# A change to a kernel

A Trainium2 kernel in Tile for eight cores. Each change is traced through the code before it is run; then its result is given, and at the end why.

## The inputs

From the reference program:

~~~python
kernel_name = 'mk_conv_seq_d2_conv_nchw512_r2_0c22c0'
~~~

The reference program's inputs, by name, type and shape, before any split over the cores:

~~~text
x: bfloat16 [4, 256, 32, 32]
L0_conv_Wb: bfloat16 [256, 256]
L0_conv_Wc: bfloat16 [256, 256]
L0_conv_Wd: bfloat16 [256, 256]
L0_conv_gamma: bfloat16 [1]
L1_conv_gamma: bfloat16 [256]
L1_conv_beta: bfloat16 [256]
L1_conv_wq: bfloat16 [256, 256]
L1_conv_bq: bfloat16 [256]
L1_conv_wk: bfloat16 [256, 256]
L1_conv_bk: bfloat16 [256]
L1_conv_wv: bfloat16 [256, 256]
L1_conv_bv: bfloat16 [256]
L1_conv_wp: bfloat16 [256, 256]
L1_conv_bp: bfloat16 [256]
~~~

## The kernel

This version passes the check below.

~~~python
import contextlib
from concourse import bass, mybir
from concourse.libnrt import (
    PhysicalAddress,
    get_dma_mask_from_physical,
    logical_to_physical_core_id,
)
BF = mybir.dt.bfloat16
F32 = mybir.dt.float32
I32 = mybir.dt.int32
ACT = mybir.ActivationFunctionType
ALU = mybir.AluOpType
AX = mybir.AxisListType
ET = mybir.EngineType
P = 128
GROUPS = [list(range(8))]
CHUNKS = [(0, 128), (128, 128), (256, 128), (384, 128)]
NORM2_MAX = 480.0
RECIP_MIN, RECIP_MAX = 1e-30, 1e24
def input_shard_spec():
    return {"x": (("core_a", "core_b"), None, None, None)}
def _phys(arm, rank):
    lg = arm.logical - arm.logical % 8 + rank
    return logical_to_physical_core_id(lg, arm.node_id_4)
def _route(arm, rank):
    ph = _phys(arm, rank)
    pa = PhysicalAddress.from_phys(ph, node_id=arm.node_id_4)
    mask = get_dma_mask_from_physical(arm.pa.phys, pa.phys)
    return dict(pid=pa.pnc, routing_id=pa.rid, dma_engine_mask=mask)
def _incs(arm, ranks):
    return sum(
        bin(get_dma_mask_from_physical(_phys(arm, r), arm.pa.phys)).count("1")
        for r in ranks
    )
def kernel(tc, ins, outs):
    nc = tc.nc
    x, out = ins["x"], outs[0]
    pe, act, dve, pool = nc.tensor, nc.scalar, nc.vector, nc.gpsimd
    Exp = ACT.Exp
    xv = x[0].rearrange("(t p) h w -> p t (h w)", p=P)
    ov = out[:, :, :, :].rearrange("b (t p) h w -> b p t (h w)", p=P)
    with contextlib.ExitStack() as es:
        cst = es.enter_context(tc.tile_pool(name="cst", bufs=1))
        big = es.enter_context(tc.tile_pool(name="big", bufs=1))
        wk = es.enter_context(tc.tile_pool(name="wk", bufs=2))
        sm = es.enter_context(tc.tile_pool(name="sm", bufs=4))
        psb = es.enter_context(
            tc.tile_pool(name="psb", bufs=2, space=bass.MemoryType.PSUM)
        )
        psm = es.enter_context(
            tc.tile_pool(name="psm", bufs=4, space=bass.MemoryType.PSUM)
        )
        def mm(*a, **k):
            k.setdefault("skip_group_check", True)
            return pe.matmul(*a, **k)
        st_p = cst.tile([P, 4], F32, name="st_p")
        dTp = big.tile([P, 4, 257], BF, name="dTp")
        kp = big.tile([P, 2, 512], BF, name="kp")
        vp = big.tile([P, 4, 4, 65], BF, name="vp")
        fl8 = cst.tile([1, 8, 1], F32, name="fl8")
        gats = [
            [big.tile([P, 2, 2, 2, w], BF, name="gat%d%d" % (c, sd)) for sd in range(2)]
            for c, (n0, w) in enumerate(CHUNKS)
        ]
        fx1p = big.tile([P, 2, 512], BF, name="fx1p")
        fgat = big.tile([P, 8, 1024], BF, name="fgat")
        def wload(name, eng):
            t = big.tile([P, 2, 256], BF, name="n_" + name)
            eng.dma_start(
                out=t[:], in_=ins[name][:, :].rearrange("(t p) c -> p t c", p=P)
            )
            return t
        wb = wload("L0_conv_Wb", act)
        wc = wload("L0_conv_Wc", act)
        wd = wload("L0_conv_Wd", act)
        act.preload_act_table_set("natural_log_exp_and_others")
        half = nc.sync.partition_id() % 2
        xq = big.tile([P, 2, 512], BF, name="xq")
        xp = big.tile([P, 2, 512], BF, name="xp")
        def xload(t, c, peer):
            n0, w = CHUNKS[c]
            at = nc.sync.snap(2 * n0 + w - half * w if peer else half * w + 2 * n0)
            nc.sync.dma_start(out=t[:, :, n0 : n0 + w], in_=xv[:, :, bass.ds(at, w)])
        xload(xq, 0, False)
        for c in range(1, len(CHUNKS)):
            xload(xq, c, False)
        for c in range(len(CHUNKS)):
            xload(xp, c, True)
        wq = wload("L1_conv_wq", nc.sync)
        wkk = wload("L1_conv_wk", nc.sync)
        wv = wload("L1_conv_wv", nc.sync)
        wp = wload("L1_conv_wp", nc.sync)
        with contextlib.ExitStack() as es2:
            cc = es2.enter_context(
                tc.collective(
                    replica_groups=GROUPS,
                    shared_outs=[st_p[:], dTp[:], kp[:], vp[:], fl8[:], fx1p[:], fgat[:]]
                    + [g[:] for gg in gats for g in gg],
                    sems=6 + 2 * len(CHUNKS),
                )
            )
            es3 = es2.enter_context(contextlib.ExitStack())
            es3.enter_context(
                tc.manual_schedule(engines={ET.PE, ET.Activation, ET.DVE, ET.Pool})
            )
            s_st, s_k0, s_k1, s_v0, s_fl, s_dT = cc.sems[:6]
            s_g = cc.sems[6:]
            wz = cst.tile([P, 512], BF, name="wz")
            dve.memset(wz[:], 0.0)
            avg = cst.tile([P, P], F32, name="avg")
            dve.memset(avg[:], 1.0 / P)
            ident = cst.tile([P, P], BF, name="ident")
            pool.memset(ident[:], 1.0)
            pool.affine_select(
                out=ident[:], in_=ident[:], compare_op=ALU.is_equal, fill=0.0, base=0,
                pattern=[[-1, P]], channel_multiplier=1,
            )
            g0b = cst.tile([P, 1], BF, name="g0b")
            pool.dma_start(
                out=g0b[:], in_=ins["L0_conv_gamma"][:].partition_broadcast(P)
            )
            dT = big.tile([P, 4, 257], BF, name="dT")
            pool.memset(dT[:, :, 256:257], 1.0)
            grp = cst.tile([P, 16, 8], F32, name="grp")
            pool.memset(grp[:], 1.0 / 8192)
            pool.affine_select(
                out=grp[:], in_=grp[:], compare_op=ALU.is_ge, fill=0.0, base=0,
                pattern=[[-8, 16], [0, 8]], channel_multiplier=1,
            )
            pool.affine_select(
                out=grp[:], in_=grp[:], compare_op=ALU.is_ge, fill=0.0, base=7,
                pattern=[[8, 16], [0, 8]], channel_multiplier=-1,
            )
            vrow = cst.tile([12, P], BF, name="vrow")
            for i, n in enumerate(["gamma", "beta", "bq", "bk", "bv", "bp"]):
                pool.dma_start(
                    out=vrow[2 * i : 2 * i + 2, :],
                    in_=ins["L1_conv_" + n][:].rearrange("(t p) -> t p", p=P),
                )
            ind = cst.tile([P, 2, 1], BF, name="ind")
            pool.memset(ind[:], 0.0)
            pool.memset(ind[0:64, 0:1, :], 1.0)
            pool.memset(ind[64:128, 1:2, :], 1.0)
            oneb = cst.tile([P, 1], BF, name="oneb")
            pool.memset(oneb[:], 1.0)
            eps = cst.tile([P, 1], F32, name="eps")
            pool.memset(eps[:], 1e-5)
            ones = cst.tile([P, 1], F32, name="ones")
            pool.memset(ones[:], 1.0)
            v = big.tile([P, 4, 4, 65], BF, name="v")
            pool.memset(v[:, :, :, 64:65], 1.0)
            def spin(n):
                wps = psm.tile([P, 512], F32, name="wps", tag="m")
                for i in range(4 * n):
                    mm(wps[:, 0:P], wz[:, 0:P], wz[:, 0:P], start=True, stop=True)
            spin(6)
            def send_peer(dst, src, sem):
                for arm in tc.SwitchCoreId([ET.Pool], n=256):
                    cc.remote_dma(
                        dst, src, remote_sem=sem, **_route(arm, (arm.logical % 8) ^ 1)
                    )
            def copy(eng, o, i):
                (act.copy if eng is act else dve.tensor_copy)(out=o, in_=i)
            def wtrans(w, name, eng):
                ps = psm.tile([P, 2, 256], BF, name="ps_wt", tag="m")
                for ot in range(2):
                    for ct in range(2):
                        pe.transpose(
                            ps[:, ct, ot * P : (ot + 1) * P],
                            w[:, ot, ct * P : (ct + 1) * P],
                            ident[:],
                        )
                t = big.tile([P, 2, 256], BF, name="t_" + name)
                if eng is None:
                    return t, ps
                copy(eng, t[:], ps[:])
                return t
            a_sb = big.tile([P, 2, 256], BF, name="a_sb")
            for ct in range(2):
                aps = psm.tile([P, 256], F32, name="aps", tag="m")
                for ot in range(2):
                    mm(
                        aps[:], wb[:, ot, ct * P : (ct + 1) * P], wc[:, ot, :],
                        start=(ot == 0), stop=(ot == 1),
                    )
                copy((dve, act)[ct], a_sb[:, ct, :], aps[:])
            z = big.tile([P, 2, 512], BF, name="z")
            def Z(hf, ea, eb):
                n = slice(256 * hf, 256 * hf + 256)
                zps = [psm.tile([P, 256], F32, name="zp", tag="m") for mt in range(2)]
                for ct in range(2):
                    for mt in range(2):
                        mm(
                            zps[mt][:], a_sb[:, ct, mt * P : (mt + 1) * P], xq[:, ct, n],
                            start=(ct == 0), stop=(ct == 1),
                        )
                for mt in range(2):
                    copy((ea, eb)[mt], z[:, mt, n], zps[mt][:])
            g0 = cst.tile([P, 1], F32, name="g0")
            dps = psm.tile([P, 2, 256], BF, name="dps", tag="m")
            wdT = big.tile([P, 2, 256], BF, name="wdT")
            def WDT():
                for ot in range(2):
                    for ct in range(2):
                        pe.transpose(
                            dps[:, ct, ot * P : (ot + 1) * P],
                            wd[:, ot, ct * P : (ct + 1) * P], ident[:],
                        )
            def WDT2():
                act.activation(out=wdT[:], in_=dps[:], func=ACT.Copy, scale=g0[:])
            def DT(jp, eng):
                dp = psm.tile([P, 2, 256], F32, name="dp", tag="m")
                for jj in range(2):
                    j = 2 * jp + jj
                    for ct in range(2):
                        mm(
                            dp[:, jj, :], xq[:, ct, j * P : (j + 1) * P], wdT[:, ct, :],
                            start=(ct == 0), stop=(ct == 1),
                        )
                copy(eng, dT[:, 2 * jp : 2 * jp + 2, 0:256], dp[:])
            x1 = big.tile([P, 2, 512], BF, name="x1")
            junk = big.tile([P, 2, P], BF, name="junk")
            sta = cst.tile([P, 4, 4], F32, name="sta")
            shift = cst.tile([P, 1], F32, name="shift")
            rs4 = cst.tile([P, 4], F32, name="rs4")
            ex, accL, ats, xas = {}, {}, {}, {}
            def FIRST():
                sh = psm.tile([P, P], F32, name="sh", tag="m")
                sp = psb.tile([P, 4, 256], F32, name="sp", tag="b")
                nmx = cst.tile([P, 1], F32, name="nmx0")
                def m1(ct):
                    mm(sh[:], xq[:, ct, 0:P], z[:, ct, 0:P], start=(ct == 0), stop=(ct == 1))
                def ms(j, ct):
                    mm(
                        sp[:, j, :], xq[:, ct, j * P : (j + 1) * P], z[:, ct, 0:256],
                        start=(ct == 0), stop=(ct == 1),
                    )
                m1(0)
                ms(0, 0)
                m1(1)
                ms(0, 1)
                dve.reduce_max(out=nmx[:], in_=sh[:], axis=AX.X, negate=True)
                for j in (1, 2):
                    ms(j, 0)
                    ms(j, 1)
                sh2 = psm.tile([P, 1], F32, name="sh2", tag="m")
                mm(sh2[:], avg[:], nmx[:], start=True, stop=True)
                dve.tensor_copy(out=shift[:], in_=sh2[:])
                ms(3, 0)
                ms(3, 1)
                e = ex[0] = wk.tile([P, 1024], BF, name="ex")
                act.activation(
                    out=e[:], in_=sp[:].rearrange("p a b -> p (a b)"), func=Exp, bias=shift[:]
                )
            def L0S(s):
                e = ex[s] = wk.tile([P, 1024], BF, name="ex")
                sp = psb.tile([P, 1024], F32, name="sp", tag="b")
                for j in range(8 if s > 1 else 4):
                    xk = (xq, xp)[j // 4 if s > 1 else 1]
                    w = 128 if s > 1 else 256
                    n0 = s * P if s > 1 else 0
                    for ct in range(2):
                        mm(
                            sp[:, j * w : (j + 1) * w], xk[:, ct, j % 4 * P : (j % 4 + 1) * P],
                            z[:, ct, n0 : n0 + w], start=(ct == 0), stop=(ct == 1),
                        )
                act.activation(out=e[:], in_=sp[:], func=Exp, bias=shift[:])
            def L0PVT(i, mid=None):
                accL[i] = psm.tile([P, 257], F32, name="accL", tag="m")
                for j in range(8):
                    mm(
                        accL[i][:, 0:257], ex[i][:, j * P : (j + 1) * P],
                        (dT, dTp)[j // 4][:, j % 4, :], start=(j == 0), stop=(j == 7),
                    )
                    if mid and j == 5:
                        mid()
            def L0PV(s):
                hf, m0 = s // 2, 4 * (s % 2)
                d = (dT, dTp)[s % 2]
                for ii in range(2):
                    i = 2 * hf + ii
                    if m0 == 0:
                        accL[i] = psm.tile([P, 257], F32, name="accL", tag="m")
                    for jj in range(4):
                        mm(
                            accL[i][:], ex[s][:, 256 * jj + ii * P : 256 * jj + (ii + 1) * P],
                            d[:, jj, :], start=(m0 + jj == 0), stop=(m0 + jj == 7),
                        )
            def L0N2(i):
                dve.reciprocal(out=rs4[:, i : i + 1], in_=accL[i][:, 256:257])
                at = ats[i] = wk.tile([P, 256], BF, name="at")
                for ct in range(2):
                    act.activation(
                        out=at[:, ct * P : (ct + 1) * P], in_=accL[i][:, ct * P : (ct + 1) * P],
                        func=ACT.Copy, scale=rs4[:, i : i + 1],
                    )
            def L0N(i, eng):
                dve.reciprocal(out=rs4[:, i : i + 1], in_=accL[i][:, 256:257])
                at = ats[i] = wk.tile([P, 256], BF, name="at")
                if eng is act:
                    act.activation(
                        out=at[:], in_=accL[i][:, 0:256], func=ACT.Copy,
                        scale=rs4[:, i : i + 1],
                    )
                else:
                    dve.tensor_scalar(
                        out=at[:], in0=accL[i][:, 0:256], scalar1=rs4[:, i : i + 1],
                        scalar2=None, op0=ALU.mult,
                    )
            def L0T(i):
                n = slice(i * P, (i + 1) * P)
                tp = psm.tile([P, 2, P], BF, name="tpx", tag="m")
                for ct in range(2):
                    pe.transpose(tp[:, ct, :], ats[i][:, ct * P : (ct + 1) * P], ident[:])
                for ct in range(2):
                    dve.scalar_tensor_tensor(
                        out=x1[:, ct, n], in0=tp[:, ct, :], scalar=1.0, in1=xq[:, ct, n],
                        op0=ALU.mult, op1=ALU.add, accum_out=sta[:, ct, i : i + 1],
                    )
                for ct in range(2):
                    act.activation(
                        out=junk[:, ct, :], in_=x1[:, ct, n], func=ACT.Square,
                        accum_out=sta[:, 2 + ct, i : i + 1],
                    )
            def L0X(i, pl, tag):
                n = slice(i * P, (i + 1) * P)
                xas[i] = []
                for ct in range(2):
                    xa = pl.tile([P, P], F32, name="xa", tag=tag)
                    mm(xa[:], ident[:], xq[:, ct, n], start=True, stop=False)
                    xas[i].append(xa)
            def L0A(i, ct):
                xa = xas[i][ct]
                mm(xa[:], ats[i][:, ct * P : (ct + 1) * P], ident[:], start=False, stop=True)
                act.activation(
                    out=junk[:, ct, :], in_=xa[:], func=ACT.Square,
                    accum_out=sta[:, 2 + ct, i : i + 1],
                )
            def L0E(i):
                n = slice(i * P, (i + 1) * P)
                for ct in range(2):
                    if i == 3:
                        dve.tensor_copy(out=x1[:, ct, n], in_=xas[i][ct][:])
                    else:
                        dve.tensor_scalar(
                            out=x1[:, ct, n], in0=xas[i][ct][:], scalar1=1.0, scalar2=0.0,
                            op0=ALU.mult, op1=ALU.add, accum_out=sta[:, ct, i : i + 1],
                        )
            def L0SUM():
                for ct in range(2):
                    mm(
                        accL[2][:, ct : ct + 1], ats[3][:, ct * P : (ct + 1) * P], oneb[:],
                        start=True, stop=True,
                    )
                dve.tensor_tensor(
                    out=sta[:, 0:2, 3], in0=accL[2][:, 0:2], in1=xsum[:], op=ALU.add
                )
            WDT()
            dve.tensor_copy(out=g0[:], in_=g0b[:])
            WDT2()
            Z(0, dve, act)
            DT(0, act)
            FIRST()
            DT(1, dve)
            Z(1, act, act)
            send_peer(
                dTp[:].rearrange("p a b -> p (a b)"), dT[:].rearrange("p a b -> p (a b)"), s_dT
            )
            cc.wait_inc(s_dT, 16, acquire=[dTp[:]])
            L0S(1)
            L0PV(0)
            xsum = cst.tile([P, 2], F32, name="xsum")
            dve.tensor_reduce(out=xsum[:], in_=xq[:, :, 384:512], axis=AX.X, op=ALU.add)
            L0S(2)
            L0PV(1)
            L0N(0, dve)
            L0N(1, dve)
            L0S(3)
            L0T(0)
            L0T(1)
            L0PVT(2)
            L0N(2, dve)
            L0X(2, psm, "m")
            L0PVT(3, lambda: (L0A(2, 0), L0A(2, 1)))
            L0N2(3)
            L0E(2)
            L0X(3, psb, "b")
            L0A(3, 0)
            L0A(3, 1)
            L0SUM()
            st_o = cst.tile([P, 4], F32, name="st_o")
            dve.tensor_reduce(out=st_o[:], in_=sta[:], axis=AX.X, op=ALU.add)
            send_peer(st_p[:], st_o[:], s_st)
            vps = psm.tile([P, 12], BF, name="vps", tag="m")
            pe.transpose(vps[:], vrow[:], ident[:12, :12])
            vec = cst.tile([P, 6, 2], F32, name="vec")
            dve.tensor_copy(out=vec[:].rearrange("p a b -> p (a b)"), in_=vps[:])
            GA, BE, BQ, BK, BV, BP = range(6)
            vecb = cst.tile([P, 6, 2], BF, name="vecb")
            dve.tensor_copy(
                out=vecb[:].rearrange("p a b -> p (a b)"),
                in_=vec[:].rearrange("p a b -> p (a b)"),
            )
            xg = big.tile([P, 2, 512], BF, name="xg")
            def XG(lo):
                for ct in range(2):
                    dve.tensor_scalar(
                        out=xg[:, ct, lo : lo + 256], in0=x1[:, ct, lo : lo + 256],
                        scalar1=vec[:, GA, ct : ct + 1], scalar2=None, op0=ALU.mult,
                    )
            L0E(3)
            wqT = wtrans(wq, "wq", act)
            wkT = wtrans(wkk, "wk", act)
            wvT = wtrans(wv, "wv", act)
            XG(0)
            XG(256)
            gps = psm.tile([P, 4], F32, name="gps", tag="m")
            grp2 = grp[:].rearrange("p a b -> p (a b)")
            mm(gps[:], grp2, st_o[:], start=True, stop=False)
            spin(2)
            cc.wait_inc(s_st, 16, acquire=[st_p[:]])
            mm(gps[:], grp2, st_p[:], start=False, stop=True)
            nvar = cst.tile([P, 2], F32, name="nvar")
            for ct in range(2):
                dve.tensor_scalar(
                    out=nvar[:, ct : ct + 1], in0=gps[:, ct : ct + 1],
                    scalar1=gps[:, ct : ct + 1], scalar2=gps[:, 2 + ct : 3 + ct],
                    op0=ALU.mult, op1=ALU.subtract,
                )
            mg = cst.tile([P, 2], F32, name="mg")
            dve.tensor_tensor(out=mg[:], in0=gps[:, 0:2], in1=vec[:, GA, :], op=ALU.mult)
            hn = big.tile([P, 2, 512], BF, name="hn")
            xc = big.tile([P, 2, 256], BF, name="xc")
            for ct in range(2):
                dve.tensor_scalar(
                    out=xc[:, ct, :], in0=xg[:, ct, 0:256], scalar1=mg[:, ct : ct + 1],
                    scalar2=None, op0=ALU.subtract,
                )
            lnv = cst.tile([P, 2], F32, name="lnv")
            act.activation(out=lnv[:], in_=nvar[:], func=ACT.Ln, bias=eps[:], scale=-1.0)
            rstd = cst.tile([P, 2], F32, name="rstd")
            act.activation(out=rstd[:], in_=lnv[:], func=Exp, scale=-0.5)
            bps = psm.tile([P, 3, 2], F32, name="bps", tag="m")
            bias = cst.tile([P, 4, 2], F32, name="bias")
            for s, w in ((0, wqT), (1, wkT), (2, wvT)):
                for ot in range(2):
                    for ct in range(2):
                        mm(
                            bps[:, s, ot : ot + 1], w[:, ct, ot * P : (ot + 1) * P],
                            vecb[:, BE, ct : ct + 1],
                            start=(s == 0 and ot == 0 and ct == 0), stop=True,
                        )
            dve.tensor_tensor(
                out=bias[:, 0:3, :], in0=bps[:, 0:3, :], in1=vec[:, BQ : BV + 1, :], op=ALU.add
            )
            bvb = cst.tile([P, 2], BF, name="bvb")
            wpT = wtrans(wp, "wp", act)
            spin(2)
            for ct in range(2):
                dve.tensor_scalar(
                    out=hn[:, ct, 0:256], in0=xc[:, ct, :], scalar1=rstd[:, ct : ct + 1],
                    scalar2=None, op0=ALU.mult,
                )
            for ct in range(2):
                dve.tensor_scalar(
                    out=hn[:, ct, 256:512], in0=xg[:, ct, 256:512], scalar1=mg[:, ct : ct + 1],
                    scalar2=rstd[:, ct : ct + 1], op0=ALU.subtract, op1=ALU.mult,
                )
            q = big.tile([P, 2, 512], BF, name="q")
            k = big.tile([P, 2, 512], BF, name="k")
            def proj(dst, w, b, hp, eng, lo=0, hi=512):
                pq = psm.tile([P, 512], F32, name="pq", tag="m")
                for ct in range(2):
                    mm(
                        pq[:, lo:hi], w[:, ct, hp * P : (hp + 1) * P], hn[:, ct, lo:hi],
                        start=(ct == 0), stop=(ct == 1),
                    )
                bb = bias[:, b, hp : hp + 1]
                if eng is act:
                    act.activation(
                        out=dst[:, hp, lo:hi], in_=pq[:, lo:hi], func=ACT.Identity, bias=bb
                    )
                else:
                    dve.tensor_scalar(
                        out=dst[:, hp, lo:hi], in0=pq[:, lo:hi], scalar1=bb, scalar2=None,
                        op0=ALU.add,
                    )
            def vproj(jp):
                pv = psm.tile([P, 2, 256], F32, name="pv", tag="m")
                for jj in range(2):
                    j = 2 * jp + jj
                    for ct in range(2):
                        mm(
                            pv[:, jj, :], hn[:, ct, j * P : (j + 1) * P], wvT[:, ct, :],
                            start=(ct == 0), stop=(ct == 1),
                        )
                dve.tensor_copy(
                    out=v[:, 2 * jp : 2 * jp + 2, :, 0:64],
                    in_=pv[:].rearrange("p a (h d) -> p a h d", h=4),
                )
            NC = len(CHUNKS)
            steps = [(0, 256, hp, 0, j0, 2) for hp in range(2) for j0 in (0, 2)]
            steps += [(n0, 128, hp, 1, 0, 4) for n0 in (0, 128) for hp in range(2)]
            steps += [(256, 128, hp, side, 0, 4) for side in range(2) for hp in range(2)]
            steps += [(384, 128, hp, side, 0, 4) for hp in range(2) for side in range(2)]
            pts = {}
            def S(t):
                n0, w, hp, side, j0, nj = steps[t]
                sp = psb.tile([P, 2, nj, w], F32, name="sp2", tag="b")
                ks = (k, kp)[side]
                for jj in range(nj):
                    j = j0 + jj
                    for h in range(2):
                        mm(
                            sp[:, h, jj, :],
                            ks[64 * h : 64 * h + 64, hp, j * P : (j + 1) * P],
                            q[64 * h : 64 * h + 64, hp, n0 : n0 + w],
                            start=True, stop=True,
                        )
                pt = pts[t] = wk.tile([P, 2, nj, w], BF, name="pt", tag="pt", bufs=7)
                act.activation(out=pt[:], in_=sp[:], func=Exp, scale=0.125)
            def acc_of(t, i):
                n0, w, hp, side, j0, nj = steps[t]
                c = n0 // P + i
                return c, hp if c == NC - 1 else 0
            users = {}
            for t, st in enumerate(steps):
                for i in range(st[1] // P):
                    users.setdefault(acc_of(t, i), []).append(t)
            accs = {}
            def PV(t):
                n0, w, hp, side, j0, nj = steps[t]
                vs = (v, vp)[side]
                for i in range(w // P):
                    key = acc_of(t, i)
                    split = key[0] == NC - 1
                    first, last = users[key][0] == t, users[key][-1] == t
                    if first:
                        accs[key] = psm.tile(
                            [P, 2 if split else 4, 65], F32, name="acc", tag="m"
                        )
                    for jj in range(nj):
                        for h in range(2):
                            mm(
                                accs[key][:, h if split else 2 * hp + h, :],
                                pts[t][:, h, jj, i * P : (i + 1) * P],
                                vs[:, j0 + jj, 2 * hp + h, :],
                                start=(first and jj == 0 and h == 0),
                                stop=(last and jj == nj - 1 and h == 1),
                            )
            at2s, ans = {}, {}
            def NORM(c, g=0):
                acc = accs[c, g]
                nh = 2 if c == NC - 1 else 4
                rc = sm.tile([P, nh, 1], F32, name="rc%d" % nh)
                dve.reciprocal(out=rc[:], in_=acc[:, :, 64:65])
                an = ans[c, g] = wk.tile([P, nh, 64], BF, name="an%d" % nh)
                dve.tensor_tensor(
                    out=an[:], in0=acc[:, :, 0:64],
                    in1=rc[:].to_broadcast([P, nh, 64]), op=ALU.mult,
                )
            def TR(c, g=0, eng=dve):
                an = ans[c, g][:].rearrange("p h d -> p (h d)")
                nt_ = 1 if c == NC - 1 else 2
                tp2 = psm.tile([P, nt_, P], BF, name="tp2", tag="m")
                for ct in range(nt_):
                    pe.transpose(tp2[:, ct, :], an[:, ct * P : (ct + 1) * P], ident[:])
                at2s[c, g] = wk.tile([P, nt_, P], BF, name="at2_%d" % nt_)
                copy(eng, at2s[c, g][:], tp2[:])
            def rsc(c):
                return gats[c][0][:, 0, :, 0, :]
            def PROJ(c, eng=dve):
                n0, w = CHUNKS[c]
                pr = psm.tile([P, 2, w], F32, name="pr", tag="m")
                for ot in range(2):
                    if eng is act:
                        mm(
                            pr[:, ot, :], ident[:], x1[:, ot, n0 : n0 + w],
                            start=(ot == 0), stop=False,
                        )
                    for ct in range(2):
                        mm(
                            pr[:, ot, :], wpT[:, ct, ot * P : (ot + 1) * P],
                            at2s[c, 0][:, ct, :],
                            start=(ot == 0 and ct == 0 and eng is dve), stop=(ct == 1),
                        )
                for ot in range(2):
                    if eng is act:
                        act.activation(
                            out=rsc(c)[:, ot, :], in_=pr[:, ot, :], func=ACT.Identity,
                            bias=bias[:, 3, ot : ot + 1],
                        )
                    else:
                        dve.scalar_tensor_tensor(
                            out=rsc(c)[:, ot, :], in0=pr[:, ot, :],
                            scalar=bias[:, 3, ot : ot + 1], in1=x1[:, ot, n0 : n0 + w],
                            op0=ALU.add, op1=ALU.add,
                        )
            prl = {}
            def PROJL(part):
                c = NC - 1
                n0, w = CHUNKS[c]
                for ot in range(2):
                    if part == 0:
                        prl[ot] = psb.tile([P, P], F32, name="prl", tag="b")
                        mm(
                            prl[ot][:], ident[:], x1[:, ot, n0 : n0 + w],
                            start=True, stop=False,
                        )
                    mm(
                        prl[ot][:], wpT[:, part, ot * P : (ot + 1) * P],
                        at2s[c, part][:, 0, :], start=False, stop=(part == 1),
                    )
                if part == 1:
                    act.activation(
                        out=rsc(c)[:, 0, :], in_=prl[0][:], func=ACT.Identity,
                        bias=bias[:, 3, 0:1],
                    )
                    dve.tensor_scalar(
                        out=rsc(c)[:, 1, :], in0=prl[1][:], scalar1=bias[:, 3, 1:2],
                        scalar2=None, op0=ALU.add,
                    )
            def SEND(c, sa, sb):
                n0, w = CHUNKS[c]
                lastc = c == NC - 1
                engs = [ET.Pool] + ([ET.SP] if c else []) + ([ET.Activation] if lastc else [])
                for arm in tc.SwitchCoreId(engs, n=256):
                    rank = arm.logical % 8
                    if rank:
                        for t in range(2):
                            cc.remote_dma(
                                gats[c][rank // 4][:, rank // 2 % 2, t, rank % 2, :],
                                rsc(c)[:, t, :],
                                remote_sem=(sa, sb)[rank // 4], **_route(arm, 0),
                            )
                    else:
                        sides = ((0, sa, pool), (1, sb, pool))
                        if c == 1:
                            sides = ((0, sa, nc.sync), (1, sb, nc.sync))
                        if c == 2:
                            sides = ((0, sa, nc.sync), (1, sb, pool))
                        if lastc:
                            sides = ((1, sb, nc.sync), (0, sa, act))
                        for sd, sem, eng in sides:
                            g = gats[c][sd]
                            cc.wait_inc(
                                sem, 2 * _incs(arm, range(4 * sd + 1 - sd, 4 * sd + 4)),
                                acquire=[g[:]] if sd else [g[:, 0, :, 1, :], g[:, 1]],
                            )
                            for b in range(2):
                                eng.dma_start(
                                    out=ov[2 * sd + b][:, :, 2 * n0 : 2 * (n0 + w)],
                                    in_=g[:, b].rearrange("p t g n -> p t (g n)"),
                                )
            def check_scores():
                nps = psm.tile([P, 16, 2], F32, name="nps", tag="m")
                for a in range(2):
                    for hp in range(2):
                        for i in range(4):
                            mm(
                                nps[:, 8 * a + 4 * hp + i, :],
                                sq[:, a, hp, i * P : (i + 1) * P],
                                ind[:].rearrange("p a b -> p (a b)"),
                                start=(a == 0 and hp == 0 and i == 0), stop=True,
                            )
                okt = cst.tile([P, 32], F32, name="okt")
                cnt = cst.tile([P, 2], F32, name="cnt")
                dve.tensor_scalar(
                    out=okt[:], in0=nps[:].rearrange("p a b -> p (a b)"),
                    scalar1=NORM2_MAX, scalar2=0.0, op0=ALU.is_le, op1=ALU.add,
                    accum_out=cnt[:, 0:1],
                )
                cl = cst.tile([P, 4], F32, name="cl")
                dve.tensor_scalar(
                    out=cl[:], in0=rs4[:], scalar1=RECIP_MIN, scalar2=RECIP_MAX,
                    op0=ALU.max, op1=ALU.min,
                )
                ok4 = cst.tile([P, 4], F32, name="ok4")
                dve.scalar_tensor_tensor(
                    out=ok4[:], in0=cl[:], scalar=1.0, in1=rs4[:],
                    op0=ALU.mult, op1=ALU.is_equal, accum_out=cnt[:, 1:2],
                )
                return cnt
            def bias_p():
                bpp = psm.tile([P, 2], F32, name="bpp", tag="m")
                dve.tensor_copy(out=bvb[:], in_=bias[:, 2, :])
                for ot in range(2):
                    for ct in range(2):
                        mm(
                            bpp[:, ot : ot + 1], wpT[:, ct, ot * P : (ot + 1) * P],
                            bvb[:, ct : ct + 1], start=(ot == 0 and ct == 0), stop=True,
                        )
                dve.tensor_tensor(
                    out=bias[:, 3, :], in0=bpp[:], in1=vec[:, BP, :], op=ALU.add
                )
            def soft_rows(sp, scale):
                nm = sm.tile([P, 1], F32, name="f_nm")
                dve.reduce_max(out=nm[:], in_=sp[:], axis=AX.X, negate=True)
                nms = sm.tile([P, 1], F32, name="f_nms")
                dve.tensor_scalar(
                    out=nms[:], in0=nm[:], scalar1=scale, scalar2=None, op0=ALU.mult
                )
                pb = wk.tile([P, 1024], BF, name="f_pb")
                act.activation(out=pb[:], in_=sp[:], func=Exp, bias=nms[:], scale=scale)
                tp = psm.tile([P, 8, P], BF, name="f_tp", tag="m")
                for j in range(8):
                    pe.transpose(tp[:, j, :], pb[:, j * P : (j + 1) * P], ident[:])
                pT = wk.tile([P, 8, P], BF, name="f_pT")
                dve.tensor_copy(out=pT[:], in_=tp[:])
                return pT
            def turn(dst, src):
                tp = psm.tile([P, 2, P], BF, name="f_t2", tag="m")
                for ct in range(2):
                    pe.transpose(tp[:, ct, :], src[:, ct * P : (ct + 1) * P], ident[:])
                dve.tensor_copy(out=dst, in_=tp[:])
            def exact():
                fx1 = big.tile([P, 2, 512], BF, name="f_x1")
                with tc.For_i(0, 512, P) as i:
                    n = bass.ds(i, P)
                    sp = psb.tile([P, 1024], F32, name="f_sp", tag="b")
                    for mh, xk in ((0, xq), (1, xp)):
                        for ct in range(2):
                            mm(
                                sp[:, mh * 512 : (mh + 1) * 512], z[:, ct, n], xk[:, ct, :],
                                start=(ct == 0), stop=(ct == 1),
                            )
                    pT = soft_rows(sp, 1.0)
                    up = psm.tile([P, 257], F32, name="f_up", tag="m")
                    for j in range(8):
                        mm(
                            up[:], pT[:, j, :], (dT, dTp)[j // 4][:, j % 4, :],
                            start=(j == 0), stop=(j == 7),
                        )
                    rs = sm.tile([P, 1], F32, name="f_rs")
                    dve.reciprocal(out=rs[:], in_=up[:, 256:257])
                    at = wk.tile([P, 256], BF, name="f_at")
                    dve.tensor_scalar(
                        out=at[:], in0=up[:, 0:256], scalar1=rs[:], scalar2=None, op0=ALU.mult
                    )
                    a2 = wk.tile([P, 2, P], BF, name="f_a2")
                    turn(a2[:], at)
                    dve.tensor_tensor(out=fx1[:, :, n], in0=a2[:], in1=xq[:, :, n], op=ALU.add)
                send_peer(fx1p[:], fx1[:], s_st)
                cc.wait_inc(s_st, 16, acquire=[fx1p[:]])
                st = cst.tile([P, 2, 2, 6], F32, name="f_st")
                mv = cst.tile([P, 2, 2], F32, name="f_mv")
                for ct in range(2):
                    for hf, src in ((0, fx1), (1, fx1p)):
                        dve.bn_stats(out=st[:, ct, hf, :], in_=src[:, ct, :])
                    dve.bn_aggr(
                        out=mv[:, ct, :], in_=st[:, ct, :, :].rearrange("p a b -> p (a b)")
                    )
                m2 = cst.tile([P, 2], F32, name="f_m2")
                dve.tensor_tensor(out=m2[:], in0=mv[:, :, 0], in1=mv[:, :, 0], op=ALU.mult)
                dve.tensor_tensor(out=mv[:, :, 1], in0=mv[:, :, 1], in1=m2[:], op=ALU.add)
                gp = psm.tile([P, 2, 2], F32, name="f_gp", tag="m")
                mm(
                    gp[:].rearrange("p a b -> p (a b)"), grp2,
                    mv[:].rearrange("p a b -> p (a b)"), start=True, stop=True,
                )
                gm = cst.tile([P, 2, 2], F32, name="f_gm")
                dve.tensor_scalar(
                    out=gm[:], in0=gp[:], scalar1=1024.0, scalar2=None, op0=ALU.mult
                )
                var = cst.tile([P, 2], F32, name="f_var")
                dve.tensor_tensor(out=var[:], in0=gm[:, :, 0], in1=gm[:, :, 0], op=ALU.mult)
                dve.tensor_tensor(out=var[:], in0=gm[:, :, 1], in1=var[:], op=ALU.subtract)
                ln = cst.tile([P, 2], F32, name="f_ln")
                act.activation(out=ln[:], in_=var[:], func=ACT.Ln, bias=eps[:])
                ga = cst.tile([P, 2], F32, name="f_ga")
                act.activation(out=ga[:], in_=ln[:], func=Exp, scale=-0.5)
                dve.tensor_tensor(out=ga[:], in0=ga[:], in1=vec[:, GA, :], op=ALU.mult)
                fh = big.tile([P, 2, 2, 512], BF, name="f_h")
                for hf, src in ((0, fx1), (1, fx1p)):
                    for ct in range(2):
                        dve.tensor_scalar(
                            out=fh[:, hf, ct, :], in0=src[:, ct, :],
                            scalar1=gm[:, ct, 0:1], scalar2=ga[:, ct : ct + 1],
                            op0=ALU.subtract, op1=ALU.mult,
                        )
                fq = big.tile([P, 2, 512], BF, name="f_q")
                fk = big.tile([P, 2, 2, 512], BF, name="f_k")
                fv = big.tile([P, 8, 4, 65], BF, name="f_v")
                pool.memset(fv[:, :, :, 64:65], 1.0)
                for hp in range(2):
                    for dst, w, b, hf in (
                        (fq[:, hp, :], wqT, 0, 0), (fk[:, hp, 0, :], wkT, 1, 0),
                        (fk[:, hp, 1, :], wkT, 1, 1),
                    ):
                        pq = psm.tile([P, 512], F32, name="f_pq", tag="m")
                        for ct in range(2):
                            mm(
                                pq[:], w[:, ct, hp * P : (hp + 1) * P], fh[:, hf, ct, :],
                                start=(ct == 0), stop=(ct == 1),
                            )
                        dve.tensor_scalar(
                            out=dst, in0=pq[:], scalar1=bias[:, b, hp : hp + 1],
                            scalar2=None, op0=ALU.add,
                        )
                for j in range(8):
                    pv = psm.tile([P, 256], F32, name="f_pv", tag="m")
                    for ct in range(2):
                        mm(
                            pv[:], fh[:, j // 4, ct, j % 4 * P : (j % 4 + 1) * P],
                            wvT[:, ct, :], start=(ct == 0), stop=(ct == 1),
                        )
                    dve.tensor_copy(
                        out=fv[:, j, :, 0:64], in_=pv[:].rearrange("p (h d) -> p h d", h=4)
                    )
                res = big.tile([P, 2, 512], BF, name="f_res")
                qz = big.tile([P, 2, P], BF, name="f_qz")
                dve.memset(qz[:], 0.0)
                with tc.For_i(0, 512, P) as i:
                    n = bass.ds(i, P)
                    a2 = wk.tile([P, 2, P], BF, name="f_a3")
                    with tc.For_i(0, 2) as hp:
                        hs = bass.ds(hp, 1)
                        op = psm.tile([P, 2, 65], F32, name="f_op", tag="m")
                        for h in range(2):
                            hr = slice(64 * h, 64 * h + 64)
                            sp = psb.tile([P, 1024], F32, name="f_sp", tag="b")
                            dve.tensor_copy(out=qz[hr, h, :], in_=fq[hr, hs, n])
                            for hf in range(2):
                                mm(
                                    sp[:, hf * 512 : (hf + 1) * 512], qz[:, h, :],
                                    fk[:, hs, hf, :], start=True, stop=True,
                                )
                            pT = soft_rows(sp, 0.125)
                            for j in range(8):
                                mm(
                                    op[:, h, :], pT[:, j, :], fv[:, j, bass.ds(2 * hp + h, 1), :],
                                    start=(h == 0 and j == 0), stop=(j == 7),
                                )
                        rc = sm.tile([P, 2, 1], F32, name="f_rc")
                        dve.reciprocal(out=rc[:], in_=op[:, :, 64:65])
                        an = wk.tile([P, 2, 64], BF, name="f_an")
                        dve.tensor_tensor(
                            out=an[:], in0=op[:, :, 0:64], in1=rc[:].to_broadcast([P, 2, 64]),
                            op=ALU.mult,
                        )
                        tp = psm.tile([P, P], BF, name="f_t3", tag="m")
                        pe.transpose(tp[:], an[:].rearrange("p h d -> p (h d)"), ident[:])
                        dve.tensor_copy(out=a2[:, hs, :], in_=tp[:])
                    pr = psm.tile([P, 2, P], F32, name="f_pr", tag="m")
                    for ot in range(2):
                        for ct in range(2):
                            mm(
                                pr[:, ot, :], wpT[:, ct, ot * P : (ot + 1) * P], a2[:, ct, :],
                                start=(ot == 0 and ct == 0), stop=(ct == 1),
                            )
                    for ot in range(2):
                        dve.scalar_tensor_tensor(
                            out=res[:, ot, n], in0=pr[:, ot, :], scalar=bias[:, 3, ot : ot + 1],
                            in1=fx1[:, ot, n], op0=ALU.add, op1=ALU.add,
                        )
                for arm in tc.SwitchCoreId([ET.Pool], n=256):
                    rank = arm.logical % 8
                    if rank:
                        cc.remote_dma(
                            fgat[:, rank, :], res[:].rearrange("p t n -> p (t n)"),
                            remote_sem=s_v0, **_route(arm, 0),
                        )
                    else:
                        cc.wait_inc(s_v0, _incs(arm, range(1, 8)), acquire=[fgat[:]])
                        for r in range(8):
                            src = res[:] if r == 0 else fgat[:, r, :].rearrange(
                                "p (t n) -> p t n", t=2
                            )
                            for n0, w in CHUNKS:
                                a = 2 * n0 + r % 2 * w
                                pool.dma_start(
                                    out=ov[r // 2][:, :, a : a + w], in_=src[:, :, n0 : n0 + w]
                                )
            pqk = [psm.tile([P, 256], F32, name="pqk", tag="m") for i in range(2)]
            for ct in range(2):
                for i, w in ((0, wqT), (1, wkT)):
                    mm(
                        pqk[i][:], w[:, ct, 0:P], hn[:, ct, 0:256],
                        start=(ct == 0), stop=(ct == 1),
                    )
            act.activation(
                out=q[:, 0, 0:256], in_=pqk[0][:], func=ACT.Identity, bias=bias[:, 0, 0:1]
            )
            dve.tensor_scalar(
                out=k[:, 0, 0:256], in0=pqk[1][:], scalar1=bias[:, 1, 0:1], scalar2=None,
                op0=ALU.add,
            )
            proj(k, wkT, 1, 0, dve, 256, 512)
            send_peer(kp[:, 0, :], k[:, 0, :], s_k0)
            proj(q, wqT, 0, 1, dve, 0, 256)
            S(0)
            S(1)
            proj(k, wkT, 1, 1, dve, 0, 256)
            proj(k, wkT, 1, 1, dve, 256, 512)
            send_peer(kp[:, 1, :], k[:, 1, :], s_k1)
            S(2)
            vproj(0)
            S(3)
            vproj(1)
            send_peer(
                vp[:].rearrange("p a h d -> p (a h d)"),
                v[:].rearrange("p a h d -> p (a h d)"), s_v0,
            )
            cc.wait_inc(s_k0, 16, acquire=[kp[:, 0, :]])
            cc.wait_inc(s_k1, 16, acquire=[kp[:, 1, :]])
            cc.wait_inc(s_v0, 16, acquire=[vp[:]])
            S(4)
            PV(0)
            S(5)
            PV(1)
            sq = big.tile([P, 2, 2, 512], BF, name="sq")
            dve.tensor_tensor(out=sq[:, 1], in0=k[:], in1=k[:], op=ALU.mult)
            proj(q, wqT, 0, 0, dve, 256, 512)
            S(6)
            PV(2)
            proj(q, wqT, 0, 1, dve, 256, 512)
            S(7)
            PV(3)
            bias_p()
            S(8)
            PV(4)
            S(9)
            PV(5)
            NORM(0)
            S(10)
            PV(6)
            S(11)
            TR(0)
            PV(7)
            NORM(1)
            S(12)
            PROJ(0)
            SEND(0, s_g[0], s_g[1])
            PV(8)
            S(13)
            TR(1)
            PV(9)
            dve.tensor_tensor(out=sq[:, 0], in0=q[:], in1=q[:], op=ALU.mult)
            S(14)
            PROJ(1)
            SEND(1, s_g[2], s_g[3])
            PV(10)
            S(15)
            PV(11)
            NORM(2)
            PV(12)
            PV(13)
            NORM(3, 0)
            PV(14)
            TR(2)
            PV(15)
            NORM(3, 1)
            TR(3, 0, act)
            PROJ(2, act)
            SEND(2, s_g[4], s_g[5])
            PROJL(0)
            TR(3, 1)
            PROJL(1)
            SEND(3, s_g[6], s_g[7])
            cnt = check_scores()
            cps = psm.tile([1, 1], F32, name="cps", tag="m")
            mm(cps[:], cnt[:, 0:1], ones[:], start=True, stop=False)
            mm(cps[:], cnt[:, 1:2], ones[:], start=False, stop=True)
            fl = cst.tile([1, 1], F32, name="fl")
            dve.tensor_copy(out=fl[:], in_=cps[:])
            cc.remote_dma_broadcast_einops(
                fl8[:], fl[:], remote_sem=s_fl, repeat="R p f -> S p R f"
            )
            cc.wait_inc(s_fl, 16, acquire=[fl8[:]])
            tot = cst.tile([1, 1], F32, name="tot")
            dve.tensor_reduce(
                out=tot[:], in_=fl8[:].rearrange("p a b -> p (a b)"), axis=AX.X, op=ALU.add
            )
            bad = cst.tile([1, 1], I32, name="bad")
            dve.tensor_scalar(
                out=bad[:], in0=tot[:], scalar1=float(8 * P * 36), scalar2=None,
                op0=ALU.not_equal,
            )
            es3.close()
            flag = nc.values_load(
                bad[0:1, 0:1], min_val=0,
                max_val=1,
            )
            with tc.If(flag > 0):
                exact()
~~~

## The check

Each version is built for the chip and then run in the instruction-level simulator with its race detector on. The run must end, and the outputs must be finite and agree with the reference within bounds. A version can fail by a data race, a semaphore race, a deadlock, NaN or inf, wrong values, a read of memory that it has not written, or a refusal by the build. The simulator fills memory that was never written with NaN and refuses most reads of bytes that still belong to an earlier tile. Tile gives a tile its slot at its first write; tiles of one tag take their slots in the order in which the code first writes them, while other ready work may be reordered; a deadlock over slots is found when the kernel is built. The race detector takes semaphore waits and drains, with what follows from them, as order. Queue order serves between TensorE's matmuls and transposes, except in the row-tile case below; on another engine it does not order a compute instruction's write after an earlier compute instruction's read, whatever the distance. It also counts as data races, when nothing orders them, two engines on one PSUM bank and 32-partition quadrant, reads included; two matmuls from different row tiles of one tiling mode into one bank and quadrant; and two Pool instructions in which different Q7 cores both read or both write the same 16 partitions, the cores being counted from each operand's start partition. A wait on an engine's compute instruction covers its earlier compute instructions. Most reads of SBUF or PSUM bytes last written under another tensor's name are refused, padding included.

## Change 1, to the kernel above

~~~diff
--- before.py
+++ after.py
@@ -623,28 +623,24 @@
             def SEND(c, sa, sb):
                 n0, w = CHUNKS[c]
                 lastc = c == NC - 1
-                engs = [ET.Pool] + ([ET.SP] if c else []) + ([ET.Activation] if lastc else [])
+                engs = [ET.Pool, ET.SP] + ([ET.Activation] if lastc else [])
                 for arm in tc.SwitchCoreId(engs, n=256):
                     rank = arm.logical % 8
                     if rank:
-                        for t in range(2):
+                        for t in [0, 1] if lastc else [slice(0, 2)]:
                             cc.remote_dma(
                                 gats[c][rank // 4][:, rank // 2 % 2, t, rank % 2, :],
                                 rsc(c)[:, t, :],
                                 remote_sem=(sa, sb)[rank // 4], **_route(arm, 0),
                             )
                     else:
-                        sides = ((0, sa, pool), (1, sb, pool))
-                        if c == 1:
-                            sides = ((0, sa, nc.sync), (1, sb, nc.sync))
-                        if c == 2:
-                            sides = ((0, sa, nc.sync), (1, sb, pool))
+                        sides = ((0, sa, nc.sync), (1, sb, nc.sync))
                         if lastc:
                             sides = ((1, sb, nc.sync), (0, sa, act))
                         for sd, sem, eng in sides:
                             g = gats[c][sd]
                             cc.wait_inc(
-                                sem, 2 * _incs(arm, range(4 * sd + 1 - sd, 4 * sd + 4)),
+                                sem, (1 + lastc) * _incs(arm, range(4 * sd + 1 - sd, 4 * sd + 4)),
                                 acquire=[g[:]] if sd else [g[:, 0, :, 1, :], g[:, 1]],
                             )
                             for b in range(2):
~~~

### Trace

1. The diff, hunk by hunk.
 - `engs`: SP now joins the core switch for chunk 0. Chunks 1, 2 and 3 already had it.
 - Send loop: for c = 0, 1, 2, two `remote_dma` calls over `t` become one with `slice(0, 2)`. Chunk 3 keeps two.
 - `sides`: for c = 0 both waits and stores move from Pool to SP. For c = 2, side 1 moves from Pool to SP. Chunks 1 and 3 are unchanged.
 - `wait_inc`: the factor 2 becomes `1 + lastc`. This touches `s_g[0..7]` and `gats`.

2. Shapes of the merged transfer. A `gats[c][sd]` tile is `[P, 2, 2, 2, w]`, ordered b, t, g, n, and every w is 128. For rank 5 the destination is `gats[c][1][:, 0, 0:2, 1, :]`, which is [128, 2, 128]. In elements, t steps by 2·128 = 256 and n by 1. The source `rsc(c)[:, 0:2, :]` comes from `gats[c][0][:, 0, :, 0, :]`, also [128, 2, 128] with t step 256. Both are BF and the partition is dim 0 only, so no later dim steps a partition. Each run is 256 bytes, as before. The operand is a legal three-level pattern.

3. Could the merged destination cover bytes of another rank? Rank 1 writes sd 0, b 0, g 1; rank 2 writes b 1, g 0; rank 3 writes b 1, g 1. Rank 4 writes sd 1, b 0, g 0, and rank 7 writes b 1, g 1. The slot sd 0, b 0, g 0 is rank 0's own `rsc`. All eight slots are distinct, and t 0 and 1 both belong to the same rank. No overlap exists.

4. Do the semaphore counts still match? `_incs` sums the set bits of the route mask, which is what one `remote_dma` adds. For c = 0, side 0 waits for `1 * _incs` over `range(1, 4)`, and ranks 1, 2, 3 each send once on `sa`. Side 1 uses `range(4, 8)`, and ranks 4 to 7 each send once on `sb`. c = 1 and c = 2 follow the same sums. For c = 3, `lastc` is True, so the factor is 2, against the list `[0, 1]` with two sends each. A too-low count would release early and a too-high one would hang; neither arises. The exact path's `_incs(arm, range(1, 8))` with one send per rank is consistent with one increment set per transfer.

5. Is the whole source ready at the merged send? `PROJ(0)` and `PROJ(1)` write both `ot` halves on DVE before `SEND`, and `PROJ(2, act)` writes both on ACT. The single transfer reads both halves as a tracked operand, so it depends on both writers. Nothing overwrites `rsc` later.

6. Rank 0 stores on SP. The store for c = 0 reads `g[:, 0]`, which includes the local `rsc` written by DVE, plus remote bytes named in `acquire=[g[:, 0, :, 1, :], g[:, 1]]`. The wait covers the remote bytes, and Tile's data dependency covers the local ones across engines. Side 1 acquires all of `g`. The store is plain BF with no cast, so it is legal on SP: the DMA page of the Trainium skill puts plain transfers on the hardware queues. Output columns are `2*n0 : 2*(n0 + w)`, 0–256, 256–512 and so on, with separate b, hence disjoint.

7. Can SP block something that ranks 1–7 need? On rank 0, SP now waits for s_g[0], s_g[1], then [2], [3], [4], [5], then s_g[7]. Its loads (`xload`, `wq` through `wp`) come before and carry no remote wait. The peer sends of `dT`, statistics, k and v use Pool switches. The senders of chunk 0 do not need rank 0's SP waits or stores. Each wait ends in turn, and ACT's chunk-3 wait uses s_g[6]. No cycle forms.

8. Does any order rest on the removed Pool waits? After `SEND(0)`, Pool on rank 0 does further switches and the `fl` broadcast. The broadcast reads `fl` and writes `fl8`, neither tied to `gats`. Each `s_g` semaphore has one wait and one round, so running Pool ahead cannot mix increments. `exact()` writes `out` from Pool after SP's stores to the same tensor; those are tracked accesses in one context and so get a wait.

9. Weighing. No fault was met. The riskiest new access is the strided merged `remote_dma` paired with the halved wait. It is closed by `(1 + lastc)` against `[0, 1] if lastc else [slice(0, 2)]`, with equal [128, 2, 128] patterns on both ends. The expectation is a pass.

Verdict before the run: it passes the check (chance of passing: 90 in 100).

### Result

The version was refused by the build.

~~~text
AssertionError: expected contiguous dims after the partition dim: ap=[[1024, 128], [256, 2], [1, 128]]
~~~

## Trying a fix

The build refuses the merged `cc.remote_dma`. In the message 1024 is a `gats` partition's element count, 2·2·2·128, and 128 its partitions; `[256, 2]` is the t step and count, and `[1, 128]` the columns. With layout b, t, g, n, the other g's 128 elements lie between t 0 and t 1, so `slice(0, 2)` leaves a gap. Destination and `rsc(c)` have the same pattern; before the change each send had one t, a single run. Step 2 called the gapped pattern legal. A repair that keeps one `cc.remote_dma` per rank must make both ends one 256-element run. Swapping t and g in every use of `gats` does so without staging. The acquire follows, and rank 0 stores each g as a three-level pattern, as `exact()` does.

~~~diff
--- before.py
+++ after.py
@@ -569,5 +569,5 @@
                 copy(eng, at2s[c, g][:], tp2[:])
             def rsc(c):
-                return gats[c][0][:, 0, :, 0, :]
+                return gats[c][0][:, 0, 0, :, :]
             def PROJ(c, eng=dve):
                 n0, w = CHUNKS[c]
@@ -630,5 +630,5 @@
                         for t in [0, 1] if lastc else [slice(0, 2)]:
                             cc.remote_dma(
-                                gats[c][rank // 4][:, rank // 2 % 2, t, rank % 2, :],
+                                gats[c][rank // 4][:, rank // 2 % 2, rank % 2, t, :],
                                 rsc(c)[:, t, :],
                                 remote_sem=(sa, sb)[rank // 4], **_route(arm, 0),
@@ -642,11 +642,13 @@
                             cc.wait_inc(
                                 sem, (1 + lastc) * _incs(arm, range(4 * sd + 1 - sd, 4 * sd + 4)),
-                                acquire=[g[:]] if sd else [g[:, 0, :, 1, :], g[:, 1]],
+                                acquire=[g[:]] if sd else [g[:, 0, 1, :, :], g[:, 1]],
                             )
                             for b in range(2):
-                                eng.dma_start(
-                                    out=ov[2 * sd + b][:, :, 2 * n0 : 2 * (n0 + w)],
-                                    in_=g[:, b].rearrange("p t g n -> p t (g n)"),
-                                )
+                                for r in range(2):
+                                    a = 2 * n0 + r * w
+                                    eng.dma_start(
+                                        out=ov[2 * sd + b][:, :, a : a + w],
+                                        in_=g[:, b, r, :, :],
+                                    )
             def check_scores():
                 nps = psm.tile([P, 16, 2], F32, name="nps", tag="m")
~~~

Both ends become `[[1024, 128], [128, 2], [1, 128]]`, which is contiguous after the partition dim, like the `fx1` send that already builds. Tile size, eight rank slots and semaphore totals stay as they were. The stores cover the same columns in disjoint pieces of 128, with t still mapped to channels. The remaining risk is the doubled number of stores, or a fault in the SP move for chunk 0 that the refusal hid; both look small. Chance of passing: 90 in 100.

The patched version passed the check.

The pass confirms that contiguous operands cure the refusal for the check, with one send per rank kept for chunks 0 to 2; the patched version was not run on a chip. It gives up the joined store: each b now takes two stores of 128 columns per t where one wrote 256. The swapped layout and the split stores were only run together, so neither is proven alone.

## Why change 1 failed

The rule comes from the build's own assertion on the SBUF operands of `cc.remote_dma`: after the partition dim, each step has to equal the size of the dims inside it. The message names no call. The `acquire=` slice `g[:, 0, :, 1, :]` has the printed pattern too, but it also stands in the version that builds, so the pattern points to the merged sends. Source and destination had the same pattern, so the message does not tell which one was refused. Before the change `for t in range(2)` protected these lines, since it sent one dense run at a time; chunk 3 kept that form.

On a chip. The build refuses this version, so no program exists and nothing reaches a chip.

The trace in hindsight. Step 2 went wrong. It worked out the t step for both operands, then closed with "The operand is a legal three-level pattern". Legality for `cc.remote_dma` was assumed from dim 0 being the only partition dim. The printed calls hinted otherwise: `send_peer` always got whole tiles or dense slices such as `kp[:, 0, :]`, and the old send split t although one slice was shorter to write. Neither proves the rule, but they made contiguity the thing to question. Step 9 repeated the error by taking "equal [128, 2, 128] patterns on both ends" as the closing fact.

Steps 1, 7 and 8 treat the waits as something that `cc.wait_inc` runs on Pool or SP. By default `cc.wait_inc` executes nothing and holds no engine; the later `eng.dma_start` reads of the acquired `gats` wait for the count. SP does wait for `s_g[0]` and `s_g[1]`, but at its stores, so the conclusions of steps 7 and 8 do not suffer from this.

To carry over. Whenever a `cc.remote_dma` between SBUF tiles gets a new slice, as when several sends are merged into one, write out the access pattern of source and destination and check that each step after the partition dim equals the size of the dims inside it, as this builder demands.
